# A change to a kernel

A Trainium2 kernel in Tile for eight cores. Each change is traced through the code before it is run; then its result is given, and at the end why.

## The inputs

From the reference program:

~~~python
kernel_name = 'mk_vit_tower_d1_tok_img512_r4_8e197e'
~~~

The reference program's inputs, by name, type and shape, before any split over the cores:

~~~text
x: bfloat16 [128, 3, 196, 196]
L0_tok_W: bfloat16 [128, 588]
L0_tok_b: bfloat16 [128]
L0_tok_token: bfloat16 [1, 128]
L0_tok_pos: bfloat16 [197, 128]
L0_attn_q_proj: bfloat16 [8, 128, 16]
L0_attn_k_proj: bfloat16 [8, 128, 16]
L0_attn_v_proj: bfloat16 [8, 128, 16]
L0_attn_q_bias: bfloat16 [8, 16]
L0_attn_k_bias: bfloat16 [8, 16]
L0_attn_v_bias: bfloat16 [8, 16]
L0_attn_out_w: bfloat16 [128, 128]
L0_ffn_W1: bfloat16 [128, 128]
L0_ffn_b1: bfloat16 [128]
L0_ffn_W2: bfloat16 [128, 128]
L0_ffn_b2: bfloat16 [128]
~~~

## The kernel

This version passes the check below.

~~~python
import ml_dtypes
import numpy as np
import concourse.bass as bass
from concourse import mybir
from concourse.libnrt import PhysicalAddress, get_dma_mask_from_physical, logical_to_physical_core_id
BF = mybir.dt.bfloat16
F32 = mybir.dt.float32
AF = mybir.ActivationFunctionType
ALU = mybir.AluOpType
NI = 16
T = 197
NP = 196
EPS = 1e-5
GROUPS = ((0, 3), (3, 6), (6, 8))
def input_shard_spec():
    return {"x": (("core_a", "core_b", "hbm"), None, None, None)}
def _constants():
    p = np.arange(128)
    cols = {}
    cols["I"] = np.eye(128)
    cols["C"] = np.eye(128) - 1.0 / 128
    cols["tril"] = (p[:, None] >= p[None, :]).astype(np.float32)
    cols["mask8"] = (p[:, None] // 16 == np.arange(8)[None, :]).astype(np.float32)
    head = p // 16
    cols["maskP"] = ((p[:, None] >= 64) == (head[None, :] % 2 == 1)).astype(np.float32)
    row_i, row_h, row_j = p // 64, (p % 64) // 8, p % 8
    ml = np.zeros((128, 2, 128), np.float32)
    for i in range(2):
        ml[:, i, :] = (row_i[:, None] == i) & (row_h[:, None] == head[None, :]) & (row_j[:, None] >= 3)
    cols["maskL"] = ml.reshape(128, 256)
    om = np.zeros((128, 2, 32), np.float32)
    om[:, 0, :16] = 1
    om[:, 1, 16:] = 1
    cols["OM"] = om.reshape(128, 64)
    cols["ones"] = np.full((128, 1), 1.0 / 128)
    cols["me"] = (head % 2 == 0).astype(np.float32)[:, None]
    cols["mo"] = (head % 2 == 1).astype(np.float32)[:, None]
    off, n = {}, 0
    for k, v in cols.items():
        off[k] = (n, v.shape[1])
        n += v.shape[1]
    arr = np.concatenate(list(cols.values()), axis=1).astype(ml_dtypes.bfloat16)
    return arr, off
def kernel(tc, ins, outs):
    nc = tc.nc
    out = outs[0]
    x = ins["x"]
    carr, coff = _constants()
    cdram = nc.inline_tensor(carr, name="consts")
    from contextlib import ExitStack
    with ExitStack() as st:
        P1 = st.enter_context(tc.sbuf_pool(name="persist", bufs=1))
        W = st.enter_context(tc.sbuf_pool(name="work", bufs=2))
        XP = st.enter_context(tc.sbuf_pool(name="xp", bufs=8))
        EP = st.enter_context(tc.sbuf_pool(name="exps", bufs=2))
        PS = st.enter_context(tc.psum_pool(name="ps", bufs=3))
        PD = st.enter_context(tc.psum_pool(name="pd", bufs=1))
        SS = st.enter_context(tc.psum_pool(name="ss", bufs=2))
        def misc():
            return PS.tile([128, 512], F32, name="misc")
        def misc16():
            return PS.tile([128, 1024], BF, name="misc16", tag="misc")
        nc.scalar.preload_act_table_set("natural_log_exp_and_others")
        with tc.manual_schedule(engines={mybir.EngineType.Activation, mybir.EngineType.PE, mybir.EngineType.DVE, mybir.EngineType.Pool, mybir.EngineType.SP}):
            Wn = P1.tile([128, 588], BF, name="Wn")
            cst = P1.tile([128, carr.shape[1]], BF, name="cst")
            posn = P1.tile([128, 2, 128], BF, name="posn")
            rows = P1.tile([7, 128], BF, name="rows")
            wqkv = P1.tile([128, 3, 8, 16], BF, name="wqkv")
            wo = P1.tile([128, 3, 128], BF, name="wo")
            vecs = ["L0_tok_b", "L0_tok_token", "L0_attn_q_bias", "L0_attn_k_bias", "L0_attn_v_bias", "L0_ffn_b1", "L0_ffn_b2"]
            xts = [XP.tile([128, 14, 196], BF, name="xt") for _ in range(NI // 2)]
            def load_x(eng, pr, i):
                for c in range(3):
                    src = x[2 * pr + i, c].rearrange("(n p) w -> p n w", p=14)
                    eng.dma_start(out=xts[pr][64 * i + 14 * c : 64 * i + 14 * c + 14], in_=src)
            def load_row(eng, r):
                nme = vecs[r]
                src = ins[nme]
                src = src[0:1, :] if nme == "L0_tok_token" else (src[:, :].flatten().unsqueeze(0) if "bias" in nme else src[:].unsqueeze(0))
                eng.dma_start(out=rows[r : r + 1, :], in_=src)
            iden = P1.tile([128, 128], BF, name="iden")
            nc.sync.dma_start(out=iden[:], in_=cdram[:, coff["I"][0] : coff["I"][0] + 128])
            nc.scalar.dma_start(out=Wn[:], in_=ins["L0_tok_W"][:, :])
            nc.gpsimd.dma_start(out=cst[:], in_=cdram[:, :])
            load_x(nc.sync, 0, 0)
            load_x(nc.scalar, 0, 1)
            nc.scalar.dma_start(out=posn[:, 0, :], in_=ins["L0_tok_pos"][0:128, :])
            nc.scalar.dma_start(out=posn[0:69, 1, :], in_=ins["L0_tok_pos"][128:197, :])
            for r in range(7):
                load_row(nc.sync, r)
            for j, nme in enumerate(["q", "k", "v"]):
                nc.gpsimd.dma_start(out=wqkv[:, j], in_=ins[f"L0_attn_{nme}_proj"].rearrange("h d k -> d h k"))
            for j, nme in enumerate(["attn_out_w", "ffn_W1", "ffn_W2"]):
                nc.gpsimd.dma_start(out=wo[:, j], in_=ins["L0_" + nme][:, :])
            for pr in range(1, NI // 2):
                for i in range(2):
                    load_x(nc.sync, pr, i)
            def K(name):
                o, n = coff[name]
                return cst[:, o : o + n]
            I = iden[:]
            wz = P1.tile([128, 512], BF, name="wz")
            nc.vector.memset(wz[:], 0.0)
            dS = SS.tile([128, 2, 512], F32, name="dS", tag="S")
            def dummy(k, n=512, o=None):
                for _ in range(k):
                    nc.tensor.matmul((dS[:, 0] if o is None else o)[:, 0:n], lhsT=wz[:, 0:128], rhs=wz[:, 0:n], start=True, stop=True)
            dummy(11)
            Wp = P1.tile([128, 14, 2, 64], BF, name="Wp")
            nc.vector.memset(Wp[:, :, :, 42:64], 0.0)
            for i in range(2):
                nc.vector.tensor_copy(out=Wp[:, :, i, 0:42], in_=Wn[:].rearrange("h (q p) -> h p q", p=14))
            WT = P1.tile([128, 14, 128], BF, name="WT")
            for half in range(2):
                pt = misc16()
                for q in range(7):
                    src = Wp[:, half * 7 + q].rearrange("p a b -> p (a b)")
                    nc.tensor.transpose(out=pt[:, q * 128 : (q + 1) * 128], in_=src, identity=I)
                eng = nc.vector if half else nc.scalar
                (eng.tensor_copy if half else eng.copy)(out=WT[:, half * 7 : half * 7 + 7, :], in_=pt[:, 0 : 7 * 128].rearrange("p (a b) -> p a b", a=7))
            vT = P1.tile([128, 8], F32, name="vT")
            pt = misc16()
            nc.tensor.transpose(out=pt[:, 0:7], in_=rows[:], identity=I[0:7, 0:7])
            nc.vector.tensor_copy(out=vT[:, 0:7], in_=pt[:, 0:7])
            vTb = P1.tile([128, 8], BF, name="vTb")
            nc.vector.tensor_copy(out=vTb[:, 0:7], in_=pt[:, 0:7])
            tokb, tokt, qb, kb, vb, b1 = (vT[:, r : r + 1] for r in range(6))
            posb = P1.tile([128, T], F32, name="posb")
            pt = misc16()
            nc.tensor.transpose(out=pt[:, 0:128], in_=posn[:, 0, :], identity=I)
            nc.tensor.transpose(out=pt[:, 128:197], in_=posn[0:69, 1, :], identity=I[0:69, 0:69])
            nc.vector.tensor_scalar(out=posb[:, 1:T], in0=pt[:, 1:T], scalar1=tokb, scalar2=None, op0=ALU.add)
            nc.vector.tensor_scalar(out=posb[:, 0:1], in0=pt[:, 0:1], scalar1=tokt, scalar2=None, op0=ALU.add)
            h_all = P1.tile([128, NI, T], BF, name="h_all")
            nc.vector.tensor_copy(out=h_all[:, :, 0:1], in_=posb[:, 0:1].unsqueeze(1).broadcast_to([128, NI, 1]))
            mk = P1.tile([128, 4], F32, name="mk")
            nc.vector.tensor_copy(out=mk[:, 0:1], in_=K("me"))
            nc.vector.tensor_copy(out=mk[:, 1:2], in_=K("mo"))
            nc.vector.tensor_scalar(out=mk[:, 2:4], in0=mk[:, 0:2], scalar1=kb, scalar2=None, op0=ALU.mult)
            WoT = P1.tile([128, 128], BF, name="WoT")
            CWoT = P1.tile([128, 128], BF, name="CWoT")
            W1T = P1.tile([128, 128], BF, name="W1T")
            W2T = P1.tile([128, 128], BF, name="W2T")
            cc2 = P1.tile([128, 1], F32, name="cc2")
            orow = P1.tile([99, 128], F32, name="orow")
            def setup2():
                woP = P1.tile([128, 8, 16], BF, name="woP")
                nc.vector.tensor_copy(out=woP[:], in_=wo[:, 0].rearrange("n (k h) -> n h k", h=8))
                woP2 = woP[:].rearrange("n h k -> n (h k)")
                wm = P1.tile([128, 2, 128], BF, name="wm")
                nc.vector.tensor_tensor(out=wm[:], in0=wo[:, 1:3], in1=K("tril").unsqueeze(1).broadcast_to([128, 2, 128]), op=ALU.mult)
                pt = misc16()
                nc.tensor.transpose(out=pt[:, 0:128], in_=woP2, identity=I)
                nc.tensor.transpose(out=pt[:, 128:256], in_=wm[:, 0], identity=I)
                nc.tensor.transpose(out=pt[:, 256:384], in_=wm[:, 1], identity=I)
                nc.vector.tensor_copy(out=WoT[:], in_=pt[:, 0:128])
                nc.vector.tensor_copy(out=W1T[:], in_=pt[:, 128:256])
                nc.vector.tensor_copy(out=W2T[:], in_=pt[:, 256:384])
                pf = misc()
                nc.tensor.matmul(pf[:, 0:128], lhsT=woP2, rhs=K("C"), start=True, stop=True)
                nc.vector.tensor_copy(out=CWoT[:], in_=pf[:, 0:128])
                pf = misc()
                nc.tensor.matmul(pf[:, 128:129], lhsT=CWoT[:], rhs=vTb[:, 4:5], start=True, stop=True)
                nc.tensor.matmul(pf[0:99, 0:128], lhsT=vTb[:, 4:5].broadcast_to([128, 99]), rhs=WoT[:], start=True, stop=False)
                nc.tensor.matmul(pf[0:99, 0:128], lhsT=vTb[:, 6:7].broadcast_to([128, 99]), rhs=I, start=False, stop=True)
                nc.vector.tensor_copy(out=cc2[:], in_=pf[:, 128:129])
                nc.vector.tensor_copy(out=orow[:], in_=pf[0:99, 0:128])
            VMs = [P1.tile([128, 2, 8, 32], BF, name=f"VM{g}") for g in range(2)]
            for v in VMs:
                nc.vector.memset(v[:], 0.0)
            epst = P1.tile([128, 1], F32, name="epst")
            nc.vector.memset(epst[:], EPS)
            recv = [P1.tile([99, 7, (b - a) * 512], BF, name=f"recv{g}") for g, (a, b) in enumerate(GROUPS)]
            mine = [P1.tile([99, (b - a) * 512], BF, name=f"mine{g}") for g, (a, b) in enumerate(GROUPS)]
            OM = K("OM").rearrange("p (e c) -> p e c", e=2)
            maskL = K("maskL").rearrange("p (i c) -> p i c", i=2)
            wq, wk, wv = (wqkv[:, j].rearrange("p h k -> p (h k)") for j in range(3))
            def v2(ps):
                return ps[:, 0 : 2 * T].rearrange("p (i t) -> p i t", i=2)
            def flat(t):
                return t[:].rearrange("p i t -> p (i t)")
            NPR = NI // 2
            D = [dict() for _ in range(NPR)]
            def ok(*prs):
                return all(0 <= p < NPR for p in prs)
            def embed(n):
                s = D[n]
                s["h"] = h = h_all[:, 2 * n : 2 * n + 2, :]
                pe = [misc(), misc()]
                for q in range(14):
                    for i in range(2):
                        b0 = 64 * i
                        nc.tensor.matmul(
                            pe[i][:, 0:NP],
                            lhsT=WT[b0 : b0 + 42, q, :],
                            rhs=xts[n][b0 : b0 + 42, :, q : 196 : 14],
                            start=q == 0,
                            stop=q == 13,
                        )
                for i in range(2):
                    nc.vector.tensor_tensor(out=h[:, i, 1:T], in0=pe[i][:, 0:NP], in1=posb[:, 1:T], op=ALU.add)
            def center(n, fast=False):
                s = D[n]
                ph = misc()
                nc.tensor.matmul(ph[:, 0 : 2 * T], lhsT=K("C"), rhs=s["h"].rearrange("p i t -> p (i t)"), start=True, stop=True)
                s["hc"] = hc = W.tile([128, 2, T], BF, name="hc", bufs=5)
                if fast:
                    s["sq1"] = sq = W.tile([128, 2, T], BF, name="sq1")
                    nc.scalar.activation(out=sq[:], in_=v2(ph), func=AF.Square)
                nc.vector.tensor_copy(out=hc[:], in_=v2(ph))
                if not fast:
                    square(n, "hc", "1")
            def square(n, key, tag):
                s = D[n]
                s["sq" + tag] = sq = W.tile([128, 2, T], BF, name="sq" + tag)
                nc.gpsimd.tensor_tensor(out=sq[:], in0=s[key][:], in1=s[key][:], op=ALU.mult)
            def var(n, tag):
                s = D[n]
                sq = s["sq" + tag]
                s["rep" + tag] = rep = misc()
                pvv = rep[:, 400:404]
                for c in range(4):
                    o = 98 * (c % 2)
                    nc.tensor.matmul(pvv[0:99, c : c + 1], lhsT=sq[:, c // 2, o : o + 99], rhs=K("ones"), start=True, stop=True)
            def rstd(n, tag):
                s = D[n]
                rep = s["rep" + tag]
                ln = W.tile([99, 4], F32, name="ln" + tag)
                nc.scalar.activation(out=ln[:], in_=rep[0:99, 400:404], func=AF.Ln, bias=epst[0:99], scale=1.0)
                s["rs" + tag] = rs = W.tile([99, 4], BF, name="rs" + tag)
                nc.scalar.activation(out=rs[:], in_=ln[:], func=AF.Exp, scale=-0.5)
            def norm(n, tag, src, dst, bufs):
                s = D[n]
                rep, rs = s["rep" + tag], s["rs" + tag]
                for c in range(4):
                    o = (c // 2) * T + 98 * (c % 2)
                    nc.tensor.matmul(rep[:, o : o + 99], lhsT=rs[:, c : c + 1].broadcast_to([99, 128]), rhs=I[0:99, 0:99], start=True, stop=True)
                s[dst] = hn = W.tile([128, 2, T], BF, name=dst, bufs=bufs)
                nc.vector.tensor_tensor(out=hn[:], in0=s[src][:], in1=v2(rep), op=ALU.mult)
            def norm1(n):
                norm(n, "1", "hc", "hn", 2)
                s = D[n]
                s["hD"] = hD = W.tile([128, 2, 2, 64], BF, name="hD")
                s["hL"] = hL = W.tile([128, 2, 8, 8], BF, name="hL")
                hn = s["hn"]
                for i in range(2):
                    nc.gpsimd.tensor_copy(out=hD[:, i], in_=hn[:, i, 128:192].unsqueeze(1).broadcast_to([128, 2, 64]))
                for i in range(2):
                    nc.gpsimd.tensor_copy(out=hL[:, i], in_=hn[:, i, 189:197].unsqueeze(1).broadcast_to([128, 8, 8]))
            def qk_mm(n):
                s = D[n]
                s["pq"], s["pk"] = misc(), misc()
                nc.tensor.matmul(s["pq"][:, 0 : 2 * T], lhsT=wq, rhs=flat(s["hn"]), start=True, stop=True)
                nc.tensor.matmul(s["pk"][:, 0 : 2 * T], lhsT=wk, rhs=flat(s["hn"]), start=True, stop=True)
            def q_evac(n):
                s = D[n]
                s["Q"] = Q = W.tile([128, 2, T], BF, name="Q")
                nc.scalar.activation(out=Q[:], in_=v2(s["pq"]), func=AF.Identity, bias=qb, scale=1.0)
            def k_evac(n, fast=False):
                s = D[n]
                pk = s["pk"]
                s["KM"] = KM = W.tile([128, 2, 2, T], BF, name="KM")
                if fast:
                    nc.scalar.activation(out=KM[:, 1], in_=v2(pk), func=AF.Identity, bias=mk[:, 3:4], scale=mk[:, 1:2])
                for e in range(1 if fast else 2):
                    nc.vector.tensor_scalar(out=KM[:, e], in0=v2(pk), scalar1=mk[:, e : e + 1], scalar2=mk[:, 2 + e : 3 + e], op0=ALU.mult, op1=ALU.add)
                s["KP"] = KP = W.tile([128, 2, 2, 64], BF, name="KP")
                for e in range(2):
                    nc.gpsimd.tensor_copy(out=KP[:, :, e], in_=KM[:, e, :, 128:192])
                KL0 = W.tile([128, 2, 8], BF, name="KL0")
                nc.gpsimd.tensor_tensor(out=KL0[:], in0=KM[:, 0, :, 189:197], in1=KM[:, 1, :, 189:197], op=ALU.add)
                s["KL"] = KL = W.tile([128, 2, 8, 8], BF, name="KL")
                for i in range(2):
                    nc.gpsimd.tensor_tensor(
                        out=KL[:, i],
                        in0=KL0[:, i].unsqueeze(1).broadcast_to([128, 8, 8]),
                        in1=K("mask8").unsqueeze(2).broadcast_to([128, 8, 8]),
                        op=ALU.mult,
                    )
            def v_all(n):
                s = D[n]
                hn, hL, hD = s["hn"], s["hL"], s["hD"]
                pv = misc()
                for i in range(2):
                    nc.tensor.matmul(pv[:, 128 * i : 128 * i + 128], lhsT=hn[:, i, 0:128], rhs=wv, start=True, stop=True)
                nc.tensor.matmul(pv[:, 256:384], lhsT=hL[:].rearrange("p i h j -> p (i h j)"), rhs=wv, start=True, stop=True)
                s["VM"] = VM = VMs[n % 2]
                for i in range(2):
                    for e in range(2):
                        nc.vector.tensor_copy(
                            out=VM[:, i, e::2, 16 * e : 16 * e + 16],
                            in_=pv[:, 128 * i : 128 * i + 128].rearrange("p (g e d) -> p g e d", g=4, e=2)[:, :, e, :],
                        )
                s["VL"] = VL = W.tile([128, 2, 128], BF, name="VL")
                nc.vector.tensor_tensor(out=VL[:], in0=pv[:, 256:384].unsqueeze(1).broadcast_to([128, 2, 128]), in1=maskL, op=ALU.mult)
                s["pvp"] = pv = misc()
                for i in range(2):
                    nc.tensor.matmul(pv[:, 128 * i : 128 * i + 128], lhsT=hD[:, i].rearrange("p e t -> p (e t)"), rhs=wv, start=True, stop=True)
                s["VP"] = VP = W.tile([128, 2, 128], BF, name="VP")
                nc.vector.tensor_tensor(
                    out=VP[:],
                    in0=pv[:, 0:256].rearrange("p (i c) -> p i c", i=2),
                    in1=K("maskP").unsqueeze(1).broadcast_to([128, 2, 128]),
                    op=ALU.mult,
                )
            def left_mm(n):
                s = D[n]
                pv = s["pvp"]
                for i in range(2):
                    for u in range(2):
                        nc.tensor.matmul(
                            pv[64 * i + 32 * u : 64 * i + 32 * u + 32, 256 : 256 + T],
                            lhsT=s["KL"][:, i, 4 * u : 4 * u + 4].rearrange("p h j -> p (h j)"),
                            rhs=s["Q"][:, i],
                            start=True,
                            stop=True,
                        )
            def left_exp(n):
                s = D[n]
                s["Pl"] = Pl = EP.tile([128, T], BF, name="Pl")
                nc.scalar.activation(out=Pl[:], in_=s["pvp"][:, 256 : 256 + T], func=AF.Exp, scale=0.25)
            def scores(n, m):
                s = D[n]
                Q, KM, KP = s["Q"], s["KM"], s["KP"]
                if m == 0:
                    s["Pp"] = EP.tile([128, 4, 2, T], BF, name="Pp")
                    s["Pm"] = EP.tile([128, 2, 8, T], BF, name="Pm")
                    s["a"] = W.tile([128, 2, T], BF, name="a", bufs=5)
                S = [SS.tile([128, 2, 512], F32, name="S") for _ in range(2)]
                for u in range(2):
                    for g in range(4):
                        r = slice(32 * g, 32 * g + 32)
                        if m == 0:
                            lt, rh = KP[r, u].rearrange("p e t -> p (e t)"), Q[r, u]
                        else:
                            lt, rh = KM[r, u, m - 1, 0:128], Q[r, m - 1]
                        nc.tensor.matmul(S[g // 2][:, g % 2, T * u : T * u + T], lhsT=lt, rhs=rh, start=True, stop=True)
                s["S"] = S
            def pv_mm(n, i):
                s = D[n]
                s["pd"] = pd = PD.tile([128, 512], F32, name="pd")
                for which in (1, 0):
                    for step in range(4):
                        for g in range(4):
                            r = slice(32 * g, 32 * g + 32)
                            oo = pd[r, T * which : T * which + T]
                            if step == 0:
                                lt, rh = (s["VL"][:, i, r] if which == 0 else maskL[:, i, r]), s["Pl"][:]
                            elif step == 1:
                                lt, rh = (s["VP"][:, i, r] if which == 0 else K("maskP")[:, 0:32]), s["Pp"][:, g, i]
                            else:
                                e = step - 2
                                lt, rh = (s["VM"][:, i, 2 * g + e] if which == 0 else OM[:, e]), s["Pm"][:, i, 2 * g + e]
                            nc.tensor.matmul(oo, lhsT=lt, rhs=rh, start=step == 0, stop=step == 3)
            def pv_norm(n, i):
                s = D[n]
                pd = s["pd"]
                lnd = W.tile([128, T], F32, name="lnd")
                nc.scalar.activation(out=lnd[:], in_=pd[:, T : 2 * T], func=AF.Ln)
                rden = W.tile([128, T], F32, name="rden")
                nc.scalar.activation(out=rden[:], in_=lnd[:], func=AF.Exp, scale=-1.0)
                nc.vector.tensor_tensor(out=s["a"][:, i], in0=pd[:, 0:T], in1=rden[:], op=ALU.mult)
            def proj(n):
                s = D[n]
                p2 = misc()
                nc.tensor.matmul(p2[:, 0 : 2 * T], lhsT=CWoT[:], rhs=flat(s["a"]), start=True, stop=True)
                s["hc2"] = hc2 = W.tile([128, 2, T], BF, name="hc2")
                nc.vector.scalar_tensor_tensor(out=hc2[:], in0=v2(p2), scalar=cc2[:], in1=s["hc"][:], op0=ALU.add, op1=ALU.add)
                square(n, "hc2", "2")
            def ffn(n, g):
                s = D[n]
                pf = misc()
                nc.tensor.matmul(pf[:, 0 : 2 * T], lhsT=W1T[:], rhs=flat(s["hn2"]), start=True, stop=True)
                gl = W.tile([128, 2, T], BF, name="gl")
                nc.scalar.activation(out=gl[:], in_=v2(pf), func=AF.Gelu, bias=b1, scale=1.0)
                s["gl"] = gl
            def ffn_out(n, g):
                s = D[n]
                gl = s["gl"]
                po = misc()
                for i in range(2):
                    for par in range(2):
                        k = 99 - par
                        oo = po[0:k, (2 * i + par) * 128 : (2 * i + par) * 128 + 128]
                        sl = slice(par, T, 2)
                        nc.tensor.matmul(oo, lhsT=s["h"][:, i, sl], rhs=I, start=True, stop=False)
                        nc.tensor.matmul(oo, lhsT=s["a"][:, i, sl], rhs=WoT[:], start=False, stop=False)
                        nc.tensor.matmul(oo, lhsT=gl[:, i, sl], rhs=W2T[:], start=False, stop=True)
                off = (n - GROUPS[g][0]) * 512
                mv = mine[g][:, off : off + 512].rearrange("p (i r c) -> p i r c", i=2, r=2)
                pov = po[:].rearrange("p (i r c) -> p i r c", i=2, r=2)
                for par in range(2):
                    k = 99 - par
                    nc.vector.tensor_tensor(
                        out=mv[0:k, :, par], in0=pov[0:k, :, par], in1=orow[0:k].unsqueeze(1).broadcast_to([k, 2, 128]), op=ALU.add
                    )
            def ffn_batch(g):
                a, b = GROUPS[g]
                for q in range(a, b + 1):
                    if q < b:
                        ffn(q, g)
                    if q > a:
                        ffn_out(q - 1, g)
                preload()
            def preload():
                nc.scalar.preload_act_table_set("natural_log_exp_and_others")
            def exps(n, m, gp):
                if not ok(n):
                    return
                s = D[n]
                if m == 0:
                    o = s["Pp"][:, 2 * gp : 2 * gp + 2].rearrange("p g i t -> p g (i t)")
                else:
                    o = s["Pm"][:, m - 1, 4 * gp : 4 * gp + 4].rearrange("p (g e) t -> p g (e t)", e=2)
                nc.scalar.activation(out=o, in_=s["S"][gp][:, :, 0 : 2 * T], func=AF.Exp, scale=0.25)
            ends = {b + 1: g for g, (a, b) in enumerate(GROUPS)}
            def send(cc, g):
                a, b = GROUPS[g]
                for arm in tc.SwitchCoreId([mybir.EngineType.Pool, mybir.EngineType.SP], n=256):
                    r = arm.logical % 8
                    dst = logical_to_physical_core_id(arm.logical - r, arm.node_id_4, trn_type="TRN2")
                    if r == 0:
                        if g == 0:
                            cc.wait_entry_barrier(synchronizes=[recv[g][:]])
                        store(g, 0, mine[g][:])
                        a, b = GROUPS[g]
                        ev = mine[g][98:99].rearrange("p (i f) -> p i f", f=256)[:, :, 0:128]
                        nc.sync.dma_start(out=out[2 * a : 2 * b, 196:197, :].rearrange("i u c -> u i c"), in_=ev)
                        inc = 0
                        for q in range(1, 8):
                            src = logical_to_physical_core_id(arm.logical - r + q, arm.node_id_4, trn_type="TRN2")
                            inc += bin(get_dma_mask_from_physical(src, dst)).count("1")
                        cc.wait_inc(cc.sems[g], inc, acquire=[recv[g][:]])
                        for q in range(1, 8):
                            store(g, q, recv[g][:, q - 1])
                        ev = recv[g][98:99].rearrange("p r (i f) -> p r i f", f=256)[:, :, :, 0:128]
                        od = out[16:128].rearrange("(r i) t c -> t r i c", i=16)[196:197, :, 2 * a : 2 * b, :]
                        nc.sync.dma_start(out=od, in_=ev)
                    else:
                        pa = PhysicalAddress.from_phys(dst, node_id=arm.node_id_4)
                        assert pa.rid == arm.pa.rid
                        cc.remote_dma(
                            recv[g][:, r - 1],
                            mine[g][:],
                            remote_sem=cc.sems[g],
                            pid=pa.pnc,
                            routing_id=pa.rid,
                            dma_engine_mask=get_dma_mask_from_physical(arm.pa.phys, dst),
                        )
            def store(g, r, src):
                a, b = GROUPS[g]
                ev = src.rearrange("p (i f) -> p i f", f=256)
                i0, i1 = 16 * r + 2 * a, 16 * r + 2 * b
                nc.sync.dma_start(out=out[i0:i1, 0:196, :].rearrange("i (p u) c -> p i (u c)", u=2), in_=ev[0:98])
            preload()
            cc = st.enter_context(tc.collective(replica_groups=[list(range(8))], shared_outs=[r[:] for r in recv], sems=len(GROUPS)))
            embed(0)
            center(0, fast=True)
            dummy(2)
            embed(1)
            var(0, "1")
            rstd(0, "1")
            dummy(2)
            norm1(0)
            dummy(2)
            qk_mm(0)
            k_evac(0, fast=True)
            q_evac(0)
            center(1)
            dummy(2)
            v_all(0)
            left_mm(0)
            left_exp(0)
            for n in range(0, NPR + 2):
                if ok(n):
                    scores(n, 0)
                exps(n, 0, 0)
                if ok(n + 1):
                    var(n + 1, "1")
                if ok(n - 1):
                    pv_mm(n - 1, 1)
                if ok(n + 1):
                    rstd(n + 1, "1")
                exps(n, 0, 1)
                if ok(n - 1):
                    pv_norm(n - 1, 1)
                if ok(n - 2):
                    norm(n - 2, "2", "hc2", "hn2", 5)
                if n == 0:
                    setup2()
                    for m in mine:
                        nc.gpsimd.memset(m[96:99, :], 0.0)
                if n in ends:
                    ffn_batch(ends[n])
                if ok(n):
                    scores(n, 1)
                exps(n, 1, 0)
                exps(n, 1, 1)
                if ok(n + 1):
                    norm1(n + 1)
                if ok(n + 2):
                    embed(n + 2)
                if ok(n - 1):
                    proj(n - 1)
                if ok(n + 1):
                    qk_mm(n + 1)
                    k_evac(n + 1)
                    q_evac(n + 1)
                if ok(n):
                    scores(n, 2)
                exps(n, 2, 0)
                if ok(n + 2):
                    center(n + 2)
                if ok(n + 1):
                    v_all(n + 1)
                exps(n, 2, 1)
                if ok(n):
                    pv_mm(n, 0)
                if ok(n + 1):
                    left_mm(n + 1)
                if ok(n - 1):
                    var(n - 1, "2")
                if ok(n):
                    pv_norm(n, 0)
                if ok(n + 1):
                    left_exp(n + 1)
                if ok(n - 1):
                    rstd(n - 1, "2")
                if n in ends:
                    send(cc, ends[n])
~~~

## The check

Each version is built for the chip and then run in the instruction-level simulator with its race detector on. The run must end, and the outputs must be finite and agree with the reference within bounds. A version can fail by a data race, a semaphore race, a deadlock, NaN or inf, wrong values, a read of memory that it has not written, or a refusal by the build. The simulator fills memory that was never written with NaN and refuses most reads of bytes that still belong to an earlier tile. Tile gives a tile its slot at its first write; tiles of one tag take their slots in the order in which the code first writes them, while other ready work may be reordered; a deadlock over slots is found when the kernel is built. The race detector takes semaphore waits and drains, with what follows from them, as order. Queue order serves between TensorE's matmuls and transposes, except in the row-tile case below; on another engine it does not order a compute instruction's write after an earlier compute instruction's read, whatever the distance. It also counts as data races, when nothing orders them, two engines on one PSUM bank and 32-partition quadrant, reads included; two matmuls from different row tiles of one tiling mode into one bank and quadrant; and two Pool instructions in which different Q7 cores both read or both write the same 16 partitions, the cores being counted from each operand's start partition. A wait on an engine's compute instruction covers its earlier compute instructions. Most reads of SBUF or PSUM bytes last written under another tensor's name are refused, padding included.

## Change 1, to the kernel above

~~~diff
--- before.py
+++ after.py
@@ -88,7 +88,7 @@
             nc.scalar.dma_start(out=posn[:, 0, :], in_=ins["L0_tok_pos"][0:128, :])
             nc.scalar.dma_start(out=posn[0:69, 1, :], in_=ins["L0_tok_pos"][128:197, :])
             for r in range(7):
-                load_row(nc.sync, r)
+                load_row(nc.scalar if r % 2 else nc.sync, r)
             for j, nme in enumerate(["q", "k", "v"]):
                 nc.gpsimd.dma_start(out=wqkv[:, j], in_=ins[f"L0_attn_{nme}_proj"].rearrange("h d k -> d h k"))
             for j, nme in enumerate(["attn_out_w", "ffn_W1", "ffn_W2"]):
@@ -184,11 +184,13 @@
             D = [dict() for _ in range(NPR)]
             def ok(*prs):
                 return all(0 <= p < NPR for p in prs)
-            def embed(n):
-                s = D[n]
-                s["h"] = h = h_all[:, 2 * n : 2 * n + 2, :]
-                pe = [misc(), misc()]
-                for q in range(14):
+            def embed(n, half):
+                s = D[n]
+                if half == 0:
+                    s["h"] = h_all[:, 2 * n : 2 * n + 2, :]
+                    s["pe"] = [misc(), misc()]
+                pe, h = s["pe"], s["h"]
+                for q in range(7 * half, 7 * half + 7):
                     for i in range(2):
                         b0 = 64 * i
                         nc.tensor.matmul(
@@ -198,7 +200,7 @@
                             start=q == 0,
                             stop=q == 13,
                         )
-                for i in range(2):
+                for i in range(2 if half else 0):
                     nc.vector.tensor_tensor(out=h[:, i, 1:T], in0=pe[i][:, 0:NP], in1=posb[:, 1:T], op=ALU.add)
             def center(n, fast=False):
                 s = D[n]
@@ -455,10 +457,12 @@
                 nc.sync.dma_start(out=out[i0:i1, 0:196, :].rearrange("i (p u) c -> p i (u c)", u=2), in_=ev[0:98])
             preload()
             cc = st.enter_context(tc.collective(replica_groups=[list(range(8))], shared_outs=[r[:] for r in recv], sems=len(GROUPS)))
-            embed(0)
+            embed(0, 0)
+            embed(0, 1)
             center(0, fast=True)
             dummy(2)
-            embed(1)
+            embed(1, 0)
+            embed(1, 1)
             var(0, "1")
             rstd(0, "1")
             dummy(2)
@@ -476,21 +480,22 @@
                 if ok(n):
                     scores(n, 0)
                 exps(n, 0, 0)
+                exps(n, 0, 1)
                 if ok(n + 1):
                     var(n + 1, "1")
+                    rstd(n + 1, "1")
                 if ok(n - 1):
                     pv_mm(n - 1, 1)
-                if ok(n + 1):
-                    rstd(n + 1, "1")
-                exps(n, 0, 1)
+                if ok(n - 2):
+                    norm(n - 2, "2", "hc2", "hn2", 5)
                 if ok(n - 1):
                     pv_norm(n - 1, 1)
-                if ok(n - 2):
-                    norm(n - 2, "2", "hc2", "hn2", 5)
                 if n == 0:
                     setup2()
                     for m in mine:
                         nc.gpsimd.memset(m[96:99, :], 0.0)
+                if ok(n + 2):
+                    embed(n + 2, 0)
                 if n in ends:
                     ffn_batch(ends[n])
                 if ok(n):
@@ -500,24 +505,23 @@
                 if ok(n + 1):
                     norm1(n + 1)
                 if ok(n + 2):
-                    embed(n + 2)
-                if ok(n - 1):
-                    proj(n - 1)
+                    embed(n + 2, 1)
                 if ok(n + 1):
                     qk_mm(n + 1)
                     k_evac(n + 1)
                     q_evac(n + 1)
+                if ok(n - 1):
+                    proj(n - 1)
                 if ok(n):
                     scores(n, 2)
                 exps(n, 2, 0)
+                exps(n, 2, 1)
+                if ok(n):
+                    pv_mm(n, 0)
                 if ok(n + 2):
                     center(n + 2)
                 if ok(n + 1):
                     v_all(n + 1)
-                exps(n, 2, 1)
-                if ok(n):
-                    pv_mm(n, 0)
-                if ok(n + 1):
                     left_mm(n + 1)
                 if ok(n - 1):
                     var(n - 1, "2")
~~~

### Trace

**Step 1. Hunks in order.**
(a) `load_row`: odd rows of `rows` move from the SP queue to the Activation queue.
(b) `embed(n, half)`: `s["pe"] = [misc(), misc()]` is made in half 0, with q 0 to 6. Half 1 does q 7 to 13 and both evacuations. Tag `misc`, three PSUM banks.
(c) Prologue: both halves are called back to back for pairs 0 and 1.
(d) Loop top: `exps(n, 0, 1)`, `rstd(n + 1, "1")` and `norm(n - 2, "2", ...)` move up. `embed(n + 2, 0)` is placed after the n == 0 block and before `ffn_batch`.
(e) Loop middle: `embed(n + 2, 1)` follows `norm1(n + 1)`, and `proj(n - 1)` moves after `q_evac(n + 1)`.
(f) Loop end: `exps(n, 2, 1)` and `pv_mm(n, 0)` move ahead of `center(n + 2)` and `v_all(n + 1)`. `left_mm` joins the block of `v_all`.

**Step 2. Hunk (a).** Does any row lose its writer or its wait? r = 0, 2, 4, 6 go to SP and 1, 3, 5 to Activation. Each DMA writes its own partition `rows[r : r + 1, :]`. The reader is `nc.tensor.transpose(out=pt[:, 0:7], in_=rows[:], ...)`, a tile read for which dependency tracking gives a wait on all seven. The Trainium skill's DMA page says only the full completion semaphore shows that data has landed; the waits come from the tile, not from the queue. Both queues allow a plain copy without a cast. Closed.

**Step 3. Hunk (b), accumulation.** Does the split break the group? `start=q == 0` fires once per `pe[i]` in half 0, `stop=q == 13` in half 1. Each `pe[i]` is its own one-bank tile. The Trainium skill's PSUM page says a matmul without `first_mm` adds where the bit is set, and that clearing covers one bank only. Matmuls into other banks in between (`scores`, `norm1`) leave the bits alone. `range(2 if half else 0)` evacuates only in half 1. `pe[0]` uses row tiles starting at 0 and `pe[1]` at 64, in different banks. Values close.

**Step 4. Prologue.** embed(0) takes two `misc` slots and frees them at its two `tensor_tensor`. center(0) takes one, embed(1) two, var(0) one. Both halves of a pair are adjacent, so the order is that of the old single call. `rep1(0)` is held until `norm1(0)`, with at most one held tile while others come. Closed.

**Step 5. Hunk (d), n = 0, slot count.** `PS = ... bufs=3`; every `misc()` and `misc16()` shares the tag. On entry `pvp(0)` is released by `left_exp(0)`. var(1) takes one: `rep1(1)`. It is held until `norm1(1)`, whose matmuls write `rep[:, o : o + 99]` and whose DVE op reads it. `setup2` takes `misc16`, `misc`, `misc` in turn, each released by copies that follow it. Then embed(2, 0) takes two: `rep1(1)`, `pe0(2)`, `pe1(2)` fill all three slots. `scores(0, 1)` uses pool SS. `norm1(1)` needs no new `misc` tile and frees `rep1(1)`; embed(2, 1) frees the other two; `qk_mm(1)` then takes two. No tile of the tag is first written while three are held. Passes for n = 0.

**Step 6. n = 2 and 3.** `rep2(n - 2)`, made by `var(n - 1, "2")` one trip earlier, is also held on entry. With n = 2: `rep2(0)`, then `rep1(3)`; `norm(0, "2", ...)` now runs before `embed(4, 0)` and frees `rep2(0)`. embed(4, 0) brings the count to three. 2 and 3 are not in `ends`. Passes, with no slot left over.

**Step 7. n = 4.** `ends = {b + 1: g ...}` is {4: 0, 7: 1, 9: 2}. Does `ffn_batch(0)` find a slot? `var(5, "1")` writes `rep1(5)`; `norm(2, "2", ...)` frees `rep2(2)`; `ok(6)` is true, so `embed(6, 0)` writes `pe0(6)` and `pe1(6)`. Held: `rep1(5)`, `pe0(6)`, `pe1(6)`, three of three. Next `ffn_batch(0)` calls `ffn(0, 0)`: `pf = misc()` and `nc.tensor.matmul(pf[:, 0 : 2 * T], ...)`, the first write of a fourth tile. It needs a release.

The candidates: `rep1(5)` is released after the matmuls and the DVE multiply of `norm1(5)`, which stand after `ffn_batch` and `scores(4, 1)`. `pe0(6)` and `pe1(6)` are released after `embed(6, 1)`, later still, with its own matmuls on PE. So the PE instruction waits for PE instructions behind it.

**Step 8. Can reordering rescue it?** `norm1(5)` needs no new `misc` slot, so a free scheduler could lift it ahead of `pf`. But the code is under `with tc.manual_schedule(engines={... EngineType.PE, EngineType.DVE ...})`, which names all five engines; the call reads as fixing the written order on each. On that reading PE stands at `pf` for ever, a cycle found when the build allots slots. The definition of `manual_schedule` is not printed, which leaves a small doubt.

**Step 9. The old order at the same place.** There `embed(n + 2)` came after `norm1(n + 1)`. At `ffn_batch` only `rep1(5)` was held, leaving two slots: `pf` and `po` fit. The old count agrees with `bufs=3`; the new one does not.

**Step 10. Hunk (e) and n = 7, 9.** At n = 7 `ok(9)` is false, so no `pe` is held and `ok(8)` is false for `rep1`. `ffn_batch(1)` has three slots. At n = 9 the same. `proj` after `q_evac`: `pq` and `pk` are freed by DVE and ACT reads already written, then `p2` takes a slot. `hc` has five buffers: at trip n it spans pairs n - 1 to n + 2. Closed.

**Step 11. Hunk (f).** `pv_mm(n, 0)` reads `s["Pm"][:, 0]`, written by `exps(n, 1, ...)`, `Pp` by `exps(n, 0, ...)`, and `Pl(n)` from the trip before. `pd` has one slot, and `pv_norm(n - 1, 1)` frees it earlier in the trip. `v_all` holds `pvp`, then `var(n - 1, "2")` takes `rep2`; `left_exp` frees `pvp`. At most three, and never a fourth waiting behind itself. S tiles: both `exps(n, 0, ...)` precede `scores(n, 1)`, so both slots free. Closed.

**Step 12. Weighing.** No race, missing write or illegal operand emerged. The one fault is the slot cycle at n = 4: three `misc` banks held across `ffn_batch(0)`, whose first matmul needs a fourth. It is certain if the written PE order holds, and it is met at build time before any value is computed. The forecast is a deadlock over the `misc` slots.

Verdict before the run: it deadlocks (chance of passing: 4 in 100).

### Result

The version deadlocked.

~~~text
concourse.bass_interp.DeadlockException: Deadlock detected!
Tile misc_1393 (needed by I-1394, InstMatmult from kernel.py::376) is waiting for a slot of tag 'misc' (without tag= or offset=, a tile's tag is its name) of pool 'ps' (bufs=3); all of that tag's slots are held by misc_1324, misc_1377, misc_1378.
If the tiles on a line above must be live at the same time, raise bufs= for their tag or give some of them another tag.
Core 0, ins I-1396, InstActivation from kernel.py::378 deadlocked waiting for instruction I-1394, InstMatmult from kernel.py::376 to complete in instruction I-1396
Core 0, ins I-1398, InstMatmult from kernel.py::376 deadlocked waiting for instruction I-1394, InstMatmult from kernel.py::376 to start in instruction I-1398
Core 0, ins I-1400, InstActivation from kernel.py::378 deadlocked waiting for instruction I-1398, InstMatmult from kernel.py::376 to complete in instruction I-1400
Core 0, ins I-1400, InstActivation from kernel.py::378 deadlocked waiting for instruction I-1396, InstActivation from kernel.py::378 to start in instruction I-1400
Core 0, ins I-1402, InstMatmult from kernel.py::389 deadlocked waiting for instruction I-1398, InstMatmult from kernel.py::376 to start in instruction I-1402
Core 0, ins I-1403, InstMatmult from kernel.py::390 deadlocked waiting for instruction I-1398, InstMatmult from kernel.py::376 to start in instruction I-1403
Core 0, ins I-1403, InstMatmult from kernel.py::390 deadlocked waiting for instruction I-1402, InstMatmult from kernel.py::389 to start in instruction I-1403
Core 0, ins I-1404, InstMatmult from kernel.py::391 deadlocked waiting for instruction I-1396, InstActivation from kernel.py::378 to complete in instruction I-1404
Core 0, ins I-1404, InstMatmult from kernel.py::391 deadlocked waiting for instruction I-1398, InstMa
~~~

## Trying a fix

Step 7 found this: at n = 4 misc_1324, misc_1377 and misc_1378 match `rep1(5)` and both `pe(6)` tiles, filling bufs=3, while misc_1393 is `pf` of `ffn(0, 0)`, needed by I-1394. The batch needs slots first; PSUM is full, so `embed(n + 2, 0)` must follow it.

~~~diff
--- before.py
+++ after.py
@@ -495,8 +495,8 @@
                     for m in mine:
                         nc.gpsimd.memset(m[96:99, :], 0.0)
+                if n in ends:
+                    ffn_batch(ends[n])
                 if ok(n + 2):
                     embed(n + 2, 0)
-                if n in ends:
-                    ffn_batch(ends[n])
                 if ok(n):
                     scores(n, 1)
~~~

At `ffn_batch(0)` only `rep1(5)` is held, so `pf` and `po` rotate through two slots. The embed half then fills all three, but `scores(4, 1)` uses another pool and `norm1(5)` writes its existing tile. `embed(6, 1)` adds none and frees two before `qk_mm(5)`. No bank is added. The risk is a race in the reordered loop that the build deadlock hid; the counts and buffer lifetimes show none. Chance of passing: 88 in 100.

The patched version passed the check.

The pass confirms that `ffn_batch(0)` builds when only `rep1(5)` is held; the patched version was not run on a chip. The patch cures the fault for the check. It gives up one overlap: on trip n = 4, half 0 of `embed(6, 0)` no longer precedes the batch. "must follow it" is too strong: by the slot count, moving `norm1(n + 1)` ahead of the batch would also leave one slot free.

## Why change 1 failed

The rule is in the check's text and in the message: a tile takes its slot at its first write, and waits while all `bufs` slots of its tag are held. A release written behind that write in a fixed engine order comes too late. `manual_schedule`, whose definition is not printed, reads as fixing that order. In the first kernel the whole of `embed(n + 2)` stood after `ffn_batch`, which kept two slots free.

On a chip. The build stops while the instructions are being ordered, so no program exists and nothing reaches a chip.

The trace in hindsight. The forecast was right, for the right cause. Step 7 decided it, and the count in step 9 gave the order that the repair returns to for the batch.

The recount of step 10 holds: `ends` is {4: 0, 7: 1, 9: 2}, and at n = 7 and 9 `embed` is skipped. The message fits the reading of `manual_schedule` in step 8, since I-1398 waits for I-1394 to start. The patched version passed with the rest of the change in place, so the check found no second fault behind the deadlock.

To carry over. When a change splits a helper so that its PSUM tiles stay held across other code under a fixed engine order, count the held tiles of that tag at every call in between, on trips where a conditional call such as `ffn_batch` also runs. Compare the count, plus the new tile, with `bufs`.
